# A change to a kernel

A Trainium2 kernel in raw Bass. Each change is traced through the code before it is run; then its result is given, and at the end why.

## The inputs

The reference program's inputs, by name, type and shape:

~~~text
x: float32 [16, 256, 256]
ctx_2048: float32 [16, 256, 512]
mask_BxS2_if0: int32 [16, 256]
mask_BxS2_fk1: float32 [16, 256]
g_xattn: float32 [2]
g_ffn: float32 [2]
L0_xattn_W_in: float32 [256, 256]
L0_xattn_b_in: float32 [256]
L0_xattn_g_res: float32 [256]
L0_xattn_g_init: float32 [512]
L0_ffn_cn_w1: float32 [256, 256]
L0_ffn_cn_b1: float32 [256]
L0_ffn_cn_w2: float32 [256, 128]
L0_ffn_cn_b2: float32 [128]
L0_ffn_cn_w3: float32 [128, 64]
L0_ffn_cn_b3: float32 [64]
L0_ffn_cn_w4: float32 [64, 1]
L0_ffn_cn_b4: float32 [1]
L0_ffn_gc_w1: float32 [256, 128]
L0_ffn_gc_b1: float32 [128]
L0_ffn_gc_w2: float32 [128, 64]
L0_ffn_gc_b2: float32 [64]
L0_ffn_gc_w3: float32 [64, 1]
L0_ffn_gc_b3: float32 [1]
L0_ffn_adaptive_range: float32 [1]
L1_xattn_W_src: float32 [512, 512]
L1_xattn_b_src: float32 [512]
L1_xattn_W_tgt: float32 [256, 256]
L1_xattn_b_tgt: float32 [256]
L1_xattn_W_out: float32 [256, 512]
L1_xattn_b_out: float32 [256]
L1_ffn_U1: float32 [256, 64]
L1_ffn_V1: float32 [64, 1024]
L1_ffn_b1: float32 [1024]
L1_ffn_U2: float32 [1024, 64]
L1_ffn_V2: float32 [64, 256]
L1_ffn_b2: float32 [256]
~~~

## The kernel

This version passes the check below. Parts that the changes do not touch are left out, as marked.

~~~python
import math
from contextlib import ExitStack
import numpy as np
import concourse.bass as bass
from concourse import mybir
F32 = mybir.dt.float32
I32 = mybir.dt.int32
BF16 = mybir.dt.bfloat16
ALU = mybir.AluOpType
ACT = mybir.ActivationFunctionType
P = 128
B, S, D, DC = 16, 256, 256, 512
TILES = B * S // P
TS = S // P
DK = D // P
FK = DC // P
GROUP = 512
GT = GROUP // P
NG = B * S // GROUP
HEADS, HD = 8, 32
QH = 4
F = 1024
RANK = 64
CYCLES = 3
LN_EPS = 1e-5
RMS_EPS = 1e-5
LOGP = -0.001
DT = -math.log(-math.expm1(LOGP))
SCALE = 1.0 / math.sqrt(HD)
MASKED = -1e30
def need(eng, sem, count):
    if isinstance(count, int) and count <= 0:
        return
    eng.wait_ge(sem, count)
def need_alone(eng, sem, count, passed):
    if isinstance(count, int):
        return need(eng, sem, count)
    eng.wait_ge(sem, count)
    eng.sem_inc(passed, 1)
def over_pairs(eng, n, body):
    body(0, 0)
    body(1, 1)
    with eng.Fori(1, n // 2 - 1) as i:
        body(2 * i, 0)
        body(2 * i + 1, 1)
    body(n - 2, 0)
    body(n - 1, 1)
def beyond(b, n):
    return isinstance(b, int) and b >= n
def is_last(b, n):
    return isinstance(b, int) and b == n - 1
def is_first(b):
    return isinstance(b, int) and b == 0
def build(nc, x, ctx_in, lens, mask, g_xattn, g_ffn, w_in, b_in, g_res, g_init,
          cn_w1, cn_b1, cn_w2, cn_b2, cn_w3, cn_b3, cn_w4, cn_b4,
# ... lines 56 to 60 left out
    with ExitStack() as whole:
        def sb(name, shape, dt=F32, stack=whole):
            return stack.enter_context(nc.sbuf_tensor(name, shape, dt))
        def sem(name):
            return whole.enter_context(nc.semaphore(name))
        bank = [whole.enter_context(nc.psum_tensor(f"bank{i}", [P, 512], F32)) for i in range(8)]
# ... lines 67 to 118 left out
        n_st = sb("n_st", [P, TS, 6])
        n_mv = [sb(f"n_mv{s}", [P, TS, 2]) for s in range(2)]
        n_tmp = [sb(f"n_tmp{s}", [P, TS]) for s in range(2)]
        with ExitStack() as st:
            lens_i = sb("lens_i", [B, S], I32, st)
# ... lines 124 to 204 left out
        a_z_ok, a_e_ok, a_mT_ok, a_out_ps, a_xb, a_x1 = (sem("a_" + n) for n in (
            "lag_ready", "decay_ready", "mix_ready", "out_in_psum", "bias_added", "x_updated"))
        a_nbn, a_nstat, a_npre, a_next = (sem("a_" + n) for n in (
            "next_bn", "next_moments", "next_chain", "next_stats_ready"))
        b_xn_ok, b_xT_ps, b_o_ok = sem("b_xn_ready"), sem("b_xnT_in_psum"), sem("b_state_ready")
# ... lines 210 to 216 left out
        c_ctx_in = [sem(f"c_ctx_in{s}") for s in range(2)]
        c_xn_ok, c_ctxT_ps, c_ctxT_ok, c_xnT_ps, c_xnT_ok = (sem("c_" + n) for n in (
            "xn_ready", "ctxT_in_psum", "ctxT_copied", "xnT_in_psum", "xnT_copied"))
        c_k_ps, c_k_ok, c_q_ps, c_q_ok, c_v_ps, c_vraw, c_v_ok = (sem("c_" + n) for n in (
            "kT_in_psum", "kT_ready", "qT_in_psum", "qT_ready", "v_in_psum", "v_biased", "v_ready"))
        c_neg_ok, c_s_ps, c_mx_ok, c_s_ok, c_p_ok, c_inv_ok, c_pn_ok = (sem("c_" + n) for n in (
# ... lines 223 to 235 left out
        def column(v):
            return v.rearrange("(c p) -> p c", p=P)
        def row_on_all(v):
            return v.partition_broadcast(P)
# ... lines 240 to 275 left out
        WT_BANKS = len(weight_turns) // 4
        def scores_free(eng, b, hg):
            n = QH // 2 * (2 * b + hg)
            need(eng, c_pT_act, n)
            need(eng, c_pT_dve, n)
# ... lines 281 to 284 left out
            def stream_a(b, s):
                need(sp, a_u_ok, b - 1)
                need(sp, a_ssqd, b - 1)
                sp.dma_start(x_sb[:, bass.ds(TS * b, TS), :], x_dram[b]).then_inc(a_x_in[s], 16)
                sp.dma_start(a_ctx[s][:], ctx_dram[b]).then_inc(a_ctx_in[s], 16)
            over_pairs(sp, B, stream_a)
            need(sp, b_next, 2 * NG)
            def stream_c(b, s):
                need(sp, c_ctxT_ps, 2 * (b - 1))
                sp.dma_start(c_ctx[s][:], ctx_dram[b]).then_inc(c_ctx_in[s], 16)
            over_pairs(sp, B, stream_c)
            def store(n, s):
                need(sp, d_y_ok, 2 * (n + 1))
                sp.dma_start(out_dram[n], x_sb[:, bass.ds(GT * n, GT), :]
                             .rearrange("p (c k) d -> p c k d", k=TS)).then_inc(d_stored, 16)
            over_pairs(sp, NG, store)
            sp.wait_ge(d_stored, 16 * NG)
        @block.gpsimd
        def _(pool):
            nc.gpsimd.memset(ident[:], 0.0).then_inc(s_zero, 1)
            pool.wait_ge(s_zero, 1)
            nc.gpsimd.affine_select(out=ident[:], in_=ident[:], compare_op=ALU.not_equal, fill=1.0,
                                    base=0, pattern=[[-1, P]], channel_multiplier=1).then_inc(s_const, 1)
            nc.gpsimd.iota(iota_row[:], pattern=[[1, S]], base=0, channel_multiplier=0,
                           allow_small_or_imprecise_dtypes=True).then_inc(s_const, 1)
            nc.gpsimd.iota(q_col[:], pattern=[[P, TS]], base=0, channel_multiplier=1,
                           allow_small_or_imprecise_dtypes=True).then_inc(s_const, 1)
            nc.gpsimd.memset(neg_half[:], -0.5).then_inc(s_const, 1)
            pool.wait_ge(s_const, 4)
            def next_stats(b, s, tiles, mv, tmp, nstat, npre, nnext, count):
                need_alone(pool, nstat, count, s_passed)
                nc.gpsimd.tensor_scalar(tmp[:], mv[:, :, 1], LN_EPS, None, ALU.add).then_inc(npre, 1)
                nc.gpsimd.tensor_copy(mu[:, bass.ds(tiles * b, tiles)], mv[:, :, 0]).then_inc(nnext, 1)
                need(pool, npre, count)
                nc.gpsimd.tensor_tensor(rstd[:, bass.ds(tiles * b, tiles)], tmp[:],
                                        neg_half[:, 0:tiles], ALU.pow).then_inc(nnext, 1)
            def scales_a(b, s):
                need(pool, a_stat, b + 1)
                need(pool, a_xs_ok, b - 1)
                need_alone(pool, a_u_ok, b - 1, s_passed)
                nc.gpsimd.tensor_scalar(a_tmp[s][:, 0:TS], a_mv[s][:, :, 1], 1.0 + RMS_EPS,
                                        RMS_EPS * LN_EPS, ALU.mult, ALU.add).then_inc(a_pre, 1)
                need_alone(pool, a_ssqd, b + 1, s_passed)
                nc.gpsimd.tensor_scalar(a_tmp[s][:, TS:2 * TS], a_ssq[s][:], 1.0 / DC, RMS_EPS,
                                        ALU.mult, ALU.add).then_inc(a_pre, 1)
                need(pool, a_pre, 2 * b + 2)
                nc.gpsimd.tensor_tensor(a_scl[s][:], a_tmp[s][:], neg_half[:], ALU.pow).then_inc(a_scale, 1)
            def bias_a(b):
                need(pool, a_xs_ok, b + 1)
                xb = x_sb[:, bass.ds(TS * b, TS), :]
                nc.gpsimd.tensor_tensor(xb, xb, bin_b[:].unsqueeze(1).to_broadcast([P, TS, D]),
                                        ALU.add).then_inc(a_xb, 1)
            pool.wait_ge(s_scaled, 3)
            scales_a(0, 0)
            scales_a(1, 1)
            bias_a(0)
            def body_a(b, s):
                if not beyond(b + 2, B):
                    scales_a(b + 2, s)
                if not is_last(b, B):
                    bias_a(b + 1)
                next_stats(b, s, TS, n_mv[s], n_tmp[s], a_nstat, a_npre, a_next, b + 1)
            over_pairs(pool, B, body_a)
            for half in range(2):
                for g in range(4):
                    n = 4 * half + g
                    next_stats(n, g % 2, GT, b_mv[g % 2], b_tmp[g % 2], b_nstat, b_npre, b_next, n + 1)
            def bias_c(b):
                need(pool, c_xn_ok, b + 1)
                xb = x_sb[:, bass.ds(TS * b, TS), :]
                nc.gpsimd.tensor_tensor(xb, xb, bout_b[:].unsqueeze(1).to_broadcast([P, TS, D]),
                                        ALU.add).then_inc(c_xb, 1)
            def body_c(b, s):
                if not is_last(b, B):
                    bias_c(b + 1)
                if not is_first(b):
                    next_stats(b - 1, 1 - s, TS, n_mv[1 - s], n_tmp[1 - s], c_nstat, c_npre, c_next, b)
            bias_c(0)
            over_pairs(pool, B, body_c)
            next_stats(B - 1, 1, TS, n_mv[1], n_tmp[1], c_nstat, c_npre, c_next, B)
            def bias_d(n, s):
                need(pool, d_xn_ok, n + 1)
                xb = x_sb[:, bass.ds(GT * n, GT), :]
                nc.gpsimd.tensor_tensor(xb, xb, b2_b[:].unsqueeze(1).to_broadcast([P, GT, D]),
                                        ALU.add).then_inc(d_xb, 1)
            over_pairs(pool, NG, bias_d)
        @block.scalar
        def _(act):
            for dst, src in loads_a:
                act.dma_start(dst, src, allow_slow_non_contiguous=True).then_inc(s_wa, 16)
            for dst, src in loads_c:
                act.dma_start(dst, src, allow_slow_non_contiguous=True).then_inc(s_wc, 16)
            for dst, src in loads_b:
                act.dma_start(dst, src, allow_slow_non_contiguous=True).then_inc(s_wb, 16)
            for dst, src in loads_d:
                act.dma_start(dst, src, allow_slow_non_contiguous=True).then_inc(s_wd, 16)
            act.wait_ge(s_wa, 16 * len(loads_a))
            nc.scalar.activation(gates[:], gates_raw[:], ACT.Tanh).then_inc(s_gate, 1)
            act.wait_ge(s_winT_ps, 1)
            for c in range(DK):
                op = nc.scalar.activation(winT[:, c, :], bank[6][:, c * D:(c + 1) * D], ACT.Copy,
                                          scale=gres_col[:, c:c + 1])
            op.then_inc(s_winT, 1)
            for t in range(WT_BANKS):
                raw, _, f, turned = weight_turns[4 * t]
                act.wait_ge(s_wT_ps, t + 1)
                rows = 512 // turned.shape[2]
                nc.scalar.copy(turned[:, f:f + rows, :],
                               bank[4 + t % 2][:].rearrange("p (f o) -> p f o", f=rows)).then_inc(s_wT, 1)
            def decays_a(b, s):
                need(act, a_ctx_in[s], 8 * (b - s) + 16)
                need(act, a_scale, b - 1)
                for k in range(TS):
                    op = nc.scalar.activation(a_junk[s][k][:], a_ctx[s][:, k, :], ACT.Square,
                                              accum_out=a_ssq[s][:, k:k + 1])
                op.then_inc(a_ssqd, 1)
                need(act, a_z_ok, b + 1)
                need(act, a_mT_ok, b - 1)
                nc.scalar.activation(a_e[s][:], a_z[s][:], ACT.Exp, scale=-DT).then_inc(a_e_ok, 1)
            def turned_a(b, s):
                need(act, a_xsT_ps, b + 1)
                need(act, a_out_ps, b - 1)
                nc.scalar.copy(a_xsT[s][:].rearrange("p c t -> p (c t)"), bank[s][:]).then_inc(a_xsT_ok, 1)
            def body_a(b, s):
                if not beyond(b + 2, B):
                    decays_a(b + 2, s)
                if not is_last(b, B):
                    turned_a(b + 1, 1 - s)
# ... lines 413 to 415 left out
            over_pairs(act, B, body_a)
            act.wait_ge(a_nstat, B)
            act.wait_ge(s_wb, 16 * len(loads_b))
            def gelus(layer, g, count):
# ... lines 420 to 426 left out
                elif layer == 3:
                    op = nc.scalar.activation(b_h3[g][:], src[1][0:D // 4, :], ACT.Gelu, bias=cb3[:])
                else:
                    op = nc.scalar.activation(b_tt[g][:], src[0][:], ACT.Tanh, bias=cb4[:], scale=0.5)
                op.then_inc(b_ok[layer - 1], 1)
# ... lines 432 to 439 left out
                                ACT.Copy, accum_out=b_sum[:, c, 2 * g + q:2 * g + q + 1])
                    op.then_inc(b_o_ok, 1)
                cyc = CYCLES * half
                for layer in range(1, 5):
                    for g in range(4):
                        gelus(layer, g, 4 * cyc + g + 1)
                        if layer == 1 and g == 3:
                            act.wait_ge(b_gps, 3 * half + 1)
                            nc.scalar.activation(b_g1[:], bank[1][:, 0:8], ACT.Gelu, bias=gb1[:],
                                                 scale=1.0 / S).then_inc(b_gok, 1)
                        if layer == 2 and g == 1:
                            act.wait_ge(b_gps, 3 * half + 2)
                            nc.scalar.activation(b_g2[:], bank[3][0:D // 4, 0:8], ACT.Gelu,
                                                 bias=gb2[:]).then_inc(b_gok, 1)
                        if layer == 2 and g == 3:
                            act.wait_ge(b_gps, 3 * half + 3)
                            nc.scalar.activation(b_gt[:], bank[5][:, 0:8], ACT.Tanh, bias=gb3[:],
                                                 scale=0.5).then_inc(b_gok, 1)
                with act.Fori(1, CYCLES) as c:
                    for layer in range(1, 5):
                        for g in range(4):
                            gelus(layer, g, 4 * (c + cyc) + g + 1)
            act.wait_ge(b_nstat, NG)
            act.wait_ge(s_wc, 16 * len(loads_c))
            def ctxT_c(b, s):
                for h in range(2):
                    need(act, c_ctxT_ps, 2 * b + h + 1)
                    need(act, c_v_ps, b - 1)
                    nc.scalar.copy(c_ctxT[s][:, 2 * h:2 * h + 2, :].rearrange("p c t -> p (c t)"),
                                   bank[4 + h][:]).then_inc(c_ctxT_ok, 1)
            def xnT_c(b, s):
                need(act, c_xnT_ps, b + 1)
                need(act, c_out_ps, b - 1)
                nc.scalar.copy(c_xnT[s][:].rearrange("p c t -> p (c t)"), bank[5][:]).then_inc(c_xnT_ok, 1)
            def exps_c(b, hg, tc):
                n = 2 * b + hg
                need(act, c_s_ok, TS * n + tc + 1)
                need(act, c_pT_ps, QH * (n - 1))
                for j in range(QH):
                    op = nc.scalar.activation(c_p[hg][:, tc, j, :], c_s[hg][:, tc, j, :], ACT.Exp,
                                              bias=c_nmx[hg][:, tc, j:j + 1], scale=SCALE,
                                              accum_out=c_sum[hg][:, tc, j:j + 1])
                op.then_inc(c_p_ok, 1)
            def probsT_c(b, hg):
                n = 2 * b + hg
                for j in range(0, QH, 2):
                    need(act, c_pT_ps, QH * n + j + 1)
                    need(act, c_up_ps, n - 1)
                    nc.scalar.copy(c_pT[hg][:, j, :], bank[j][:]).then_inc(c_pT_act, 1)
            def update_c(b, s, hg):
                need(act, c_up_ps, 2 * b + hg + 1)
                need(act, c_out_ps, b - 1)
                nc.scalar.copy(c_upT[s][:, hg, :], bank[6][:, hg * S:(hg + 1) * S]).then_inc(c_up_ok, 1)
            def body_c(b, s):
                last, first = is_last(b, B), is_first(b)
                if not last:
                    ctxT_c(b + 1, 1 - s)
                exps_c(b, 0, 0)
                exps_c(b, 0, 1)
                if not first:
                    probsT_c(b - 1, 1)
                    update_c(b - 1, 1 - s, 1)
                exps_c(b, 1, 0)
                if not last:
                    xnT_c(b + 1, 1 - s)
                exps_c(b, 1, 1)
                probsT_c(b, 0)
                update_c(b, s, 0)
            ctxT_c(0, 0)
            xnT_c(0, 0)
            over_pairs(act, B, body_c)
            probsT_c(B - 1, 1)
            update_c(B - 1, 1, 1)
            act.wait_ge(c_nstat, B)
            act.wait_ge(s_wd, 16 * len(loads_d))
            def xnT_d(n, s):
                need(act, d_xT_ps, n + 1)
                need(act, d_p_ps, n - 1)
                for c in range(DK):
                    op = nc.scalar.copy(d_xnT[s][:, c, :], bank[4 + c][:])
                op.then_inc(d_xT_ok, 1)
            def hidden_d(n, j):
                m = 4 * n + j
                need(act, d_h_ps, m + 1)
                need(act, d_q_ps, m - 1)
                for e in range(2):
                    op = nc.scalar.activation(d_h[j % 2][:, e, :], bank[2 * (j % 2) + e][:],
                                              ACT.Gelu_apprx_tanh, bias=b1_col[:, 2 * j + e:2 * j + e + 1])
                op.then_inc(d_h_ok, 1)
            def body_d(n, s):
                hidden_d(n, 0)
                hidden_d(n, 1)
                if not is_last(n, NG):
                    xnT_d(n + 1, 1 - s)
                hidden_d(n, 2)
                hidden_d(n, 3)
            xnT_d(0, 0)
            over_pairs(act, NG, body_d)
        @block.tensor
        def _(pe):
            mm = nc.tensor.matmul
            pe.wait_ge(s_const, 4)
            pe.wait_ge(s_bchain, 4)
            for k in range(TS):
                op = nc.tensor.transpose(bank[0][:, k * B:(k + 1) * B], bound[:, k * P:(k + 1) * P],
                                         ident[0:B, 0:B])
            op.then_inc(s_boundT_ps, 1)
            pe.wait_ge(s_wa, 16 * len(loads_a))
            for c in range(DK):
                for o in range(DK):
                    op = nc.tensor.transpose(bank[6][:, c * D + o * P:c * D + (o + 1) * P],
                                             win_raw[:, o, c * P:(c + 1) * P], ident[:])
            op.then_inc(s_winT_ps, 1)
            def count(b, s):
                need(pe, s_hit, b + 1)
                need(pe, s_plug, 2 * (b - 1) - 1)
                for k in range(TS):
                    op = mm(bank[2 + s][:, 0:S], ones_bf[:], hit[s][k][:], start=k == 0, stop=k == TS - 1)
                op.then_inc(s_cnt, 1)
            over_pairs(pe, B, count)
            pe.wait_ge(s_wc, 16 * len(loads_c))
            for t in range(WT_BANKS):
                need(pe, s_wT, t - 1)
                for q in range(4):
                    raw, o, f, _ = weight_turns[4 * t + q]
                    op = nc.tensor.transpose(bank[4 + t % 2][:, q * P:(q + 1) * P],
# ... lines 566 to 569 left out
            def turn_a(b, s):
                need(pe, a_xs_ok, b + 1)
                need(pe, a_xsT_ok, b - 1)
                for c in range(DK):
                    for k in range(TS):
                        op = nc.tensor.transpose(bank[s][:, c * S + k * P:c * S + (k + 1) * P],
                                                 a_xs[s][:, k, c * P:(c + 1) * P], ident[:])
                op.then_inc(a_xsT_ps, 1)
# ... lines 578 to 590 left out
            def body_a(b, s):
                if not is_last(b, B):
                    turn_a(b + 1, 1 - s)
                mix_a(b, s)
# ... lines 595 to 599 left out
            def layer_b(layer, g, count):
# ... lines 601 to 610 left out
                elif layer == 3:
                    pe.wait_ge(b_ok[1], count)
                    op = mm(hi[0:D // 4, :], cw3[:], b_h2[g][:], start=True, stop=True)
                else:
                    pe.wait_ge(b_ok[2], count)
                    op = mm(lo[:], cw4[:], b_h3[g][:], start=True, stop=True)
                op.then_inc(b_ps[layer - 1], 1)
            def global_b(step):
                if step == 0:
                    for c in range(DK):
                        op = mm(bank[1][:, 0:8], gw1[:, c, :], b_sum[:, c, :], start=c == 0, stop=c == DK - 1)
                elif step == 1:
                    op = mm(bank[3][0:D // 4, 0:8], gw2[:], b_g1[:], start=True, stop=True)
                else:
                    op = mm(bank[5][:, 0:8], gw3[:], b_g2[:], start=True, stop=True)
                op.then_inc(b_gps, 1)
            for half in range(2):
                for g in range(4):
                    pe.wait_ge(b_xn_ok, 4 * half + g + 1)
                    need(pe, b_x2, 4 * (half - 1) + g + 1)
                    for c in range(DK):
                        for k in range(GT):
                            op = nc.tensor.transpose(bank[2 * g + c][:, k * P:(k + 1) * P],
                                                     b_xn[g][:, k, c * P:(c + 1) * P], ident[:])
                    op.then_inc(b_xT_ps, 1)
                cyc = CYCLES * half
                for layer in range(1, 5):
                    for g in range(4):
                        if layer == 1:
                            pe.wait_ge(b_o_ok, 4 * half + g + 1)
                        layer_b(layer, g, 4 * cyc + g + 1)
                        if layer == 1 and g == 3:
                            pe.wait_ge(b_ok[0], 4 * cyc + 1)
                            global_b(0)
                        if layer == 2 and g == 1:
                            pe.wait_ge(b_gok, 3 * half + 1)
                            global_b(1)
                        if layer == 2 and g == 3:
                            pe.wait_ge(b_gok, 3 * half + 2)
                            global_b(2)
                            pe.wait_ge(b_gok, 3 * half + 3)
                with pe.Fori(1, CYCLES) as c:
                    for layer in range(1, 5):
                        for g in range(4):
                            if layer == 1:
                                pe.wait_ge(b_upd, 4 * (c + cyc - 1) + g + 1)
                            layer_b(layer, g, 4 * (c + cyc) + g + 1)
                for g in range(4):
                    pe.wait_ge(b_upd, 4 * (cyc + CYCLES - 1) + g + 1)
                    for k in range(GT):
                        for c in range(DK):
                            op = nc.tensor.transpose(
                                bank[2 * g + k // 2][:, (k % 2) * D + c * P:(k % 2) * D + (c + 1) * P],
                                b_o[g][:, c, k * P:(k + 1) * P], ident[:])
                    op.then_inc(b_back, 1)
            pe.wait_ge(b_x2, NG)
            def ctxT_c(b, s):
                need(pe, c_ctx_in[s], 8 * (b - s) + 16)
                for h in range(2):
                    need(pe, (c_v_ok, c_q_ok)[h], b)
                    for c in range(2):
                        for k in range(TS):
                            f = 2 * h + c
                            op = nc.tensor.transpose(bank[4 + h][:, c * S + k * P:c * S + (k + 1) * P],
                                                     c_ctx[s][:, k, f * P:(f + 1) * P], ident[:])
                    op.then_inc(c_ctxT_ps, 1)
            def k_c(b, s):
                need(pe, c_ctxT_ok, 2 * b + 2)
                for m in range(DK):
                    for f in range(FK):
                        op = mm(bank[4][:, m * S:(m + 1) * S], wsrcT[:, f, m * P:(m + 1) * P],
                                c_ctxT[s][:, f, :], start=f == 0, stop=f == FK - 1)
                op.then_inc(c_k_ps, 1)
            def xnT_c(b, s):
                need(pe, c_xn_ok, b + 1)
                need(pe, c_ctxT_ok, 2 * b + 2)
                for c in range(DK):
                    for k in range(TS):
                        op = nc.tensor.transpose(bank[5][:, c * S + k * P:c * S + (k + 1) * P],
                                                 c_xn[s][:, k, c * P:(c + 1) * P], ident[:])
                op.then_inc(c_xnT_ps, 1)
            def v_c(b, s):
                need(pe, c_k_ok, b + 1)
                for k in range(TS):
                    for f in range(FK):
                        op = mm(bank[4][:, k * D:(k + 1) * D], c_ctxT[s][:, f, k * P:(k + 1) * P],
                                wsrcT[:, f, D:2 * D], start=f == 0, stop=f == FK - 1)
                op.then_inc(c_v_ps, 1)
            def q_c(b, s):
                need(pe, c_xnT_ok, b + 1)
                for m in range(DK):
                    for c in range(DK):
                        op = mm(bank[5][:, m * S:(m + 1) * S], wtgtT[:, c, m * P:(m + 1) * P],
                                c_xnT[s][:, c, :], start=c == 0, stop=c == DK - 1)
                op.then_inc(c_q_ps, 1)
            def scores_c(b, s, hg):
                need(pe, c_q_ok, b + 1)
                need(pe, c_k_ok, b + 1)
                scores_free(pe, b, hg - 1)
                need(pe, c_s_ok, TS * (2 * b + hg))
                for tc in range(TS):
                    for j in range(QH):
                        rows = slice(j * HD, (j + 1) * HD)
                        op = mm(bank[j][:, tc * S:(tc + 1) * S], c_qT[s][rows, hg, tc * P:(tc + 1) * P],
                                c_kT[s][rows, hg, :], start=True, stop=True)
                op.then_inc(c_s_ps, 1)
            def probsT_c(b, hg):
                need(pe, c_pn_ok, 2 * b + hg + 1)
                n = 2 * b + hg + 2
                need(pe, c_s_ok, TS * (min(n, 2 * B) if isinstance(n, int) else n))
                for j in range(QH):
                    for q in range(TS):
                        for tc in range(TS):
                            op = nc.tensor.transpose(
                                bank[j][:, q * S + tc * P:q * S + (tc + 1) * P],
                                c_p[hg][:, tc, j, q * P:(q + 1) * P], ident[:])
                    op.then_inc(c_pT_ps, 1)
            def update_c(b, s, hg):
                scores_free(pe, b, hg + 1)
                need(pe, c_v_ok, b + 1)
                need(pe, c_up_ok, 2 * b + hg)
                for q in range(TS):
                    for j in range(QH):
                        h = QH * hg + j
                        op = mm(bank[6][j * HD:(j + 1) * HD, hg * S:(hg + 1) * S],
                                c_v[s][:, q, h * HD:(h + 1) * HD], c_pT[hg][:, j, q * S:(q + 1) * S],
                                start=q == 0, stop=q == TS - 1)
                op.then_inc(c_up_ps, 1)
            def out_c(b, s):
                need(pe, c_up_ok, 2 * b + 2)
                need(pe, c_x3, b)
                for k in range(TS):
                    for f in range(2 * DK):
                        src = c_xnT[s][:, f, :] if f < DK else c_upT[s][:, f - DK, :]
                        op = mm(bank[7][:, k * D:(k + 1) * D], src[:, k * P:(k + 1) * P], woutT[:, f, :],
                                start=f == 0, stop=f == 2 * DK - 1)
                op.then_inc(c_out_ps, 1)
            def body_c(b, s):
                last, first = is_last(b, B), is_first(b)
                scores_c(b, s, 0)
                if not last:
                    ctxT_c(b + 1, 1 - s)
                    k_c(b + 1, 1 - s)
                if not first:
                    probsT_c(b - 1, 1)
                if not last:
                    v_c(b + 1, 1 - s)
                if not first:
                    update_c(b - 1, 1 - s, 1)
                scores_c(b, s, 1)
                if not first:
                    out_c(b - 1, 1 - s)
                if not last:
                    xnT_c(b + 1, 1 - s)
                probsT_c(b, 0)
                if not last:
                    q_c(b + 1, 1 - s)
                update_c(b, s, 0)
            ctxT_c(0, 0)
            k_c(0, 0)
            xnT_c(0, 0)
            v_c(0, 0)
            q_c(0, 0)
            over_pairs(pe, B, body_c)
            probsT_c(B - 1, 1)
            update_c(B - 1, 1, 1)
            out_c(B - 1, 1)
            pe.wait_ge(s_wd, 16 * len(loads_d))
            pe.wait_ge(c_x3, B)
            def xnT_d(n, s):
                need(pe, d_xn_ok, n + 1)
                need(pe, d_p_ok, n)
                for c in range(DK):
                    for k in range(GT):
                        op = nc.tensor.transpose(bank[4 + c][:, k * P:(k + 1) * P],
                                                 d_xn[s][:, k, c * P:(c + 1) * P], ident[:])
                op.then_inc(d_xT_ps, 1)
            def lowrank_d(n, s):
                need(pe, d_xT_ok, n + 1)
                for c in range(DK):
                    op = mm(bank[4][:], u1_sb[:, c, :], d_xnT[s][:, c, :], start=c == 0, stop=c == DK - 1)
                op.then_inc(d_p_ps, 1)
            def hidden_d(n, s, j):
                need(pe, d_p_ok, n + 1)
                need(pe, d_h_ok, 4 * n + j - 1)
                for e in range(2):
                    rows = slice(e * RANK, (e + 1) * RANK)
                    op = mm(bank[2 * (j % 2) + e][:], v1_sb[rows, j, :], d_pT[s][rows, :],
                            start=True, stop=True)
                op.then_inc(d_h_ps, 1)
            def second_d(n, s, j):
                need(pe, d_h_ok, 4 * n + j + 1)
                need(pe, d_q_ok, n)
                for e in range(2):
                    op = mm(bank[6][e * RANK:(e + 1) * RANK, :], u2_sb[:, 2 * j + e, :],
                            d_h[j % 2][:, e, :], start=j == 0, stop=j == 3)
                op.then_inc(d_q_ps, 1)
            def out_d(n, s, half):
                need(pe, d_q_ok, n + 1)
                need(pe, d_y_ok, 2 * n + half)
                for k in range(2):
                    t = 2 * half + k
                    op = mm(bank[7][:, k * D:(k + 1) * D], d_qT[s][:, t * P:(t + 1) * P], v2_sb[:],
                            start=True, stop=True)
                op.then_inc(d_y_ps, 1)
            def body_d(n, s):
                first, last = is_first(n), is_last(n, NG)
                hidden_d(n, s, 0)
                hidden_d(n, s, 1)
                if not last:
                    xnT_d(n + 1, 1 - s)
                if not first:
                    out_d(n - 1, 1 - s, 0)
                second_d(n, s, 0)
                hidden_d(n, s, 2)
                second_d(n, s, 1)
                hidden_d(n, s, 3)
                if not last:
                    lowrank_d(n + 1, 1 - s)
                if not first:
# ... lines 831 to 839 left out
        def _(dve):
# ... lines 841 to 858 left out
            def hits(b, s):
                need(dve, s_cnt, b - 1)
                for k in range(TS):
                    op = v.tensor_scalar(hit[s][k][:], iota_row[:], boundT[:, k, bass.ds(b, 1)], None,
                                         ALU.is_equal)
                op.then_inc(s_hit, 1)
            def plugs(b, s):
                need(dve, s_cnt, b + 1)
                v.tensor_scalar(bmask[s][:], bank[2 + s][:, 0:S], 1.0, None, ALU.min).then_inc(s_plug, 1)
                need(dve, s_plug, 2 * b + 1)
                v.tensor_tensor_scan(plug1[s][:], ones_full[:], bmask[s][:], 0.0, ALU.mult, ALU.add)\
                    .then_inc(s_plug, 1)
                need(dve, s_plug, 2 * b + 2)
                v.tensor_scalar(plug_b[:, b, :], plug1[s][:], -1.0, 0.0, ALU.add, ALU.max)
            def body_plug(b, s):
                if not is_last(b, B):
                    hits(b + 1, 1 - s)
                plugs(b, s)
# ... lines 877 to 883 left out
            v.tensor_scalar(b2_b[:], b2_b[:], gates[:, 3:4], None, ALU.mult).then_inc(s_scaled, 1)
            dve.wait_ge(s_scaled, 3)
            def next_moments(b, s, nbn, nstat, nnext, x_ok):
                need_alone(dve, x_ok, b + 1, s_passed)
                for k in range(TS):
                    op = v.bn_stats(n_st[:, k, :], x_sb[:, bass.ds(TS * b + k, 1), :].rearrange("p o d -> p (o d)"))
                op.then_inc(nbn, 1)
                need(dve, nbn, b + 1)
                need_alone(dve, nnext, 2 * (b - 1), s_passed)
                for k in range(TS):
                    op = v.bn_aggr(n_mv[s][:, k, :], n_st[:, k, :])
                op.then_inc(nstat, 1)
            def moments_a(b, s):
                need_alone(dve, a_x_in[s], 8 * (b - s) + 16, s_passed)
                for k in range(TS):
                    op = v.bn_stats(a_st[s][:, k, :], x_sb[:, bass.ds(TS * b + k, 1), :].rearrange("p o d -> p (o d)"))
                op.then_inc(a_bn, 1)
                need(dve, a_e_ok, b - 1)
                for q in range(TS):
                    op = v.tensor_scalar(a_z[s][:, q, :], plug_b[:, bass.ds(b, 1), :].rearrange("p o t -> p (o t)"),
                                         q_col[:, q:q + 1], -1.0, ALU.subtract, ALU.max)
                op.then_inc(a_z_ok, 1)
                need(dve, a_bn, b + 1)
                need_alone(dve, a_scale, b - 1, s_passed)
                for k in range(TS):
                    op = v.bn_aggr(a_mv[s][:, k, :], a_st[s][:, k, :])
                op.then_inc(a_stat, 1)
            def operands_a(b, s):
                need(dve, a_stat, b + 1)
                need(dve, a_scale, b + 1)
                need(dve, a_xsT_ps, b - 1)
                for k in range(TS):
                    op = v.tensor_scalar(a_xs[s][:, k, :], x_sb[:, bass.ds(TS * b + k, 1), :].rearrange("p o d -> p (o d)"),
                                         a_mv[s][:, k, 0:1], a_scl[s][:, k:k + 1], ALU.subtract, ALU.mult)
                op.then_inc(a_xs_ok, 1)
                need(dve, a_ctx_in[s], 8 * (b - s) + 16)
                need(dve, a_out_ps, b - 1)
                for k in range(TS):
                    op = v.scalar_tensor_tensor(a_u[s][:, k, :], a_ctx[s][:, k, 0:D],
                                                a_scl[s][:, TS + k:TS + k + 1], ginit_b[:], ALU.mult, ALU.mult)
                op.then_inc(a_u_ok, 1)
                need(dve, a_e_ok, b + 1)
                v.scalar_tensor_tensor(a_mT[s][:].rearrange("p q t -> p (q t)"),
                                       a_e[s][:].rearrange("p q t -> p (q t)"), 1.5,
                                       a_e[s][:].rearrange("p q t -> p (q t)"), ALU.is_le, ALU.mult)\
                    .then_inc(a_mT_ok, 1)
            def finish_a(b, s):
                need(dve, a_out_ps, b + 1)
                need(dve, a_xb, b + 1)
                xb = x_sb[:, bass.ds(TS * b, TS), :].rearrange("p k d -> p (k d)")
                v.scalar_tensor_tensor(xb, bank[2 + s][:], gates[:, 0:1], xb, ALU.mult, ALU.add).then_inc(a_x1, 1)
                next_moments(b, s, a_nbn, a_nstat, a_next, a_x1)
            def body_a(b, s):
                if not beyond(b + 2, B):
                    moments_a(b + 2, s)
                if not is_last(b, B):
                    operands_a(b + 1, 1 - s)
                finish_a(b, s)
            moments_a(0, 0)
            moments_a(1, 1)
            operands_a(0, 0)
            over_pairs(dve, B, body_a)
            dve.wait_ge(a_next, 2 * B)
            dve.wait_ge(s_wb, 16 * len(loads_b))
            v.tensor_copy(cw4[:], cw4_col[:].to_broadcast([D // 4, P])).then_inc(s_vconst, 1)
            v.tensor_copy(gw3[:], gw3_col[:].to_broadcast([D // 4, P])).then_inc(s_vconst, 1)
            v.tensor_scalar(cb4[:], cb4[:], 0.5, None, ALU.mult).then_inc(s_vconst, 1)
            v.tensor_scalar(gb3[:], gb3[:], 0.5, None, ALU.mult)
            v.tensor_scalar(k_tt[:], arange[:], sgn[:], 0.3, ALU.mult, ALU.mult).then_inc(s_vconst, 1)
            v.tensor_scalar(k_gt[:], arange[:], sgn[:], 0.7, ALU.mult, ALU.mult).then_inc(s_vconst, 1)
            v.tensor_scalar(k_one[:], sgn[:], 0.1, None, ALU.mult).then_inc(s_vconst, 1)
            dve.wait_ge(s_vconst, 8)
            def cycle_b(n, g):
                dve.wait_ge(b_ok[3], n + 1)
                for q in range(2):
                    tq = b_tt[g][:, q * S:(q + 1) * S]
                    op = v.tensor_scalar(tq, tq, k_tt[:], b_kb[:, 2 * g + q:2 * g + q + 1], ALU.mult, ALU.add)
                op.then_inc(b_mid, 1)
                dve.wait_ge(b_mid, 2 * n + 1)
                need(dve, b_upd, n)
                v.tensor_tensor(b_t0[:], b_tt[g][:], b_o[g][:, 1, :], ALU.mult)
                v.tensor_tensor(b_t1[:], b_tt[g][:], b_o[g][:, 0, :], ALU.mult).then_inc(b_mid, 1)
                dve.wait_ge(b_mid, 2 * n + 2)
                v.tensor_tensor(b_o[g][:, 0, :], b_o[g][:, 0, :], b_t0[:], ALU.add)
                v.tensor_tensor(b_o[g][:, 1, :], b_o[g][:, 1, :], b_t1[:], ALU.subtract).then_inc(b_upd, 1)
            def xn_b(half):
                for g in range(4):
                    n = 4 * half + g
                    need(dve, b_xT_ps, n - 3)
                    for k in range(GT):
                        t = GT * n + k
                        op = v.tensor_scalar(b_xn[g][:, k, :], x_sb[:, t, :], mu[:, t:t + 1], rstd[:, t:t + 1],
                                             ALU.subtract, ALU.mult)
                    op.then_inc(b_xn_ok, 1)
            def moments_b(half):
                for g in range(4):
                    n = 4 * half + g
                    dve.wait_ge(b_x2, n + 1)
                    need(dve, b_nstat, n)
                    for k in range(GT):
                        op = v.bn_stats(b_st[:, k, :], x_sb[:, GT * n + k, :])
                    op.then_inc(b_nbn, 1)
                    dve.wait_ge(b_nbn, n + 1)
                    need(dve, b_next, 2 * (n - 1))
                    for k in range(GT):
                        op = v.bn_aggr(b_mv[g % 2][:, k, :], b_st[:, k, :])
                    op.then_inc(b_nstat, 1)
            xn_b(0)
            for half in range(2):
                cyc = CYCLES * half
                dve.wait_ge(b_gok, 3 * half + 3)
                v.tensor_scalar(b_kb[:], b_gt[:], k_gt[:], k_one[:], ALU.mult, ALU.add).then_inc(b_kbok, 1)
                dve.wait_ge(b_kbok, half + 1)
                for g in range(4):
                    cycle_b(4 * cyc + g, g)
                if half == 0:
                    xn_b(1)
                else:
                    moments_b(0)
                with dve.Fori(1, CYCLES) as c:
# ... lines 1004 to 1015 left out
            def xn_c(b, s):
                need(dve, c_xnT_ps, b - 1)
                for k in range(TS):
                    op = v.tensor_scalar(c_xn[s][:, k, :], x_sb[:, bass.ds(TS * b + k, 1), :].rearrange("p o d -> p (o d)"),
                                         mu[:, bass.ds(TS * b + k, 1)], rstd[:, bass.ds(TS * b + k, 1)],
                                         ALU.subtract, ALU.mult)
                op.then_inc(c_xn_ok, 1)
            def neg_c(b, s):
                v.tensor_scalar(c_neg[s][:], mask_b[:, bass.ds(b, 1), :].rearrange("p o t -> p (o t)"), 0.0, MASKED,
                                ALU.is_equal, ALU.mult).then_inc(c_neg_ok, 1)
            def biased(dst, src_bank, col, b, ps, ok):
                need(dve, ps, b + 1)
                for m in range(DK):
                    op = v.scalar_tensor_tensor(dst[:, m, :], src_bank[:, m * S:(m + 1) * S], col[:, m:m + 1],
                                                mask_b[:, bass.ds(b, 1), :].rearrange("p o t -> p (o t)"),
                                                ALU.add, ALU.mult)
                op.then_inc(ok, 1)
            def v_c(b, s):
                need(dve, c_v_ps, b + 1)
                v.tensor_tensor(c_vb[:], bank[4][:].rearrange("p (k d) -> p k d", k=TS),
                                bv_b[:].unsqueeze(1).to_broadcast([P, TS, D]), ALU.add).then_inc(c_vraw, 1)
                need(dve, c_vraw, b + 1)
                need(dve, c_up_ps, 2 * (b - 1))
                for k in range(TS):
                    op = v.tensor_scalar(c_v[s][:, k, :], c_vb[:, k, :],
                                         mask_col[:, bass.ds(b, 1), k], None, ALU.mult)
                op.then_inc(c_v_ok, 1)
            def maxima_c(b, s, hg):
                n = 2 * b + hg
# ... lines 1045 to 1056 left out
            def normalise_c(b, hg):
                n = 2 * b + hg
                need(dve, c_p_ok, TS * n + TS)
                v.reciprocal(c_inv[hg][:], c_sum[hg][:]).then_inc(c_inv_ok, 1)
                need(dve, c_inv_ok, n + 1)
                for tc in range(TS):
                    for j in range(QH):
                        pr = c_p[hg][:, tc, j, :]
                        op = v.tensor_scalar(pr, pr, c_inv[hg][:, tc, j:j + 1], None, ALU.mult)
                op.then_inc(c_pn_ok, 1)
            def probsT_c(b, hg):
                n = 2 * b + hg
                for j in range(1, QH, 2):
                    need(dve, c_pT_ps, QH * n + j + 1)
                    need(dve, c_up_ps, n - 1)
                    v.tensor_copy(c_pT[hg][:, j, :], bank[j][:]).then_inc(c_pT_dve, 1)
            def finish_c(b, s):
                need(dve, c_out_ps, b + 1)
                need(dve, c_xb, b + 1)
                xb = x_sb[:, bass.ds(TS * b, TS), :].rearrange("p k d -> p (k d)")
                v.scalar_tensor_tensor(xb, bank[7][:], gates[:, 2:3], xb, ALU.mult, ALU.add).then_inc(c_x3, 1)
                next_moments(b, s, c_nbn, c_nstat, c_next, c_x3)
            def body_c(b, s):
                last, first = is_last(b, B), is_first(b)
                maxima_c(b, s, 0)
                if not last:
                    biased(c_kT[1 - s], bank[4], bk_col, b + 1, c_k_ps, c_k_ok)
                    xn_c(b + 1, 1 - s)
                    neg_c(b + 1, 1 - s)
                if not first:
                    probsT_c(b - 1, 1)
                normalise_c(b, 0)
                if not last:
                    v_c(b + 1, 1 - s)
                maxima_c(b, s, 1)
                if not first:
                    finish_c(b - 1, 1 - s)
                probsT_c(b, 0)
                if not last:
                    biased(c_qT[1 - s], bank[5], bq_col, b + 1, c_q_ps, c_q_ok)
                normalise_c(b, 1)
            xn_c(0, 0)
            neg_c(0, 0)
            biased(c_kT[0], bank[4], bk_col, 0, c_k_ps, c_k_ok)
            v_c(0, 0)
            biased(c_qT[0], bank[5], bq_col, 0, c_q_ps, c_q_ok)
            over_pairs(dve, B, body_c)
            probsT_c(B - 1, 1)
            finish_c(B - 1, 1)
            dve.wait_ge(c_next, 2 * B)
            def xn_d(n, s):
                need(dve, d_xT_ps, n - 1)
                for k in range(GT):
                    t = bass.ds(GT * n + k, 1)
                    op = v.tensor_scalar(d_xn[s][:, k, :], x_sb[:, t, :].rearrange("p o d -> p (o d)"),
                                         mu[:, t], rstd[:, t], ALU.subtract, ALU.mult)
                op.then_inc(d_xn_ok, 1)
            def lowrank_d(n, s):
                need(dve, d_p_ps, n + 1)
                need(dve, d_h_ps, 4 * (n - 1))
                v.tensor_copy(d_pT[s][:], bank[4][:]).then_inc(d_p_ok, 1)
            def second_d(n, s):
                need(dve, d_q_ps, 4 * n + 4)
                need(dve, d_y_ps, 2 * (n - 1))
                v.tensor_copy(d_qT[s][:], bank[6][:]).then_inc(d_q_ok, 1)
            def out_d(n, half):
                need(dve, d_y_ps, 2 * n + half + 1)
                need(dve, d_xb, n + 1)
                xh = x_sb[:, bass.ds(GT * n + 2 * half, 2), :].rearrange("p k d -> p (k d)")
                v.scalar_tensor_tensor(xh, bank[7][:], gates[:, 3:4], xh, ALU.mult, ALU.add).then_inc(d_y_ok, 1)
            def body_d(n, s):
                first, last = is_first(n), is_last(n, NG)
                if not last:
                    xn_d(n + 1, 1 - s)
                if not first:
                    out_d(n - 1, 0)
                if not last:
                    lowrank_d(n + 1, 1 - s)
                if not first:
                    out_d(n - 1, 1)
                second_d(n, s)
# ... lines 1138 to 1142 left out
INPUTS = ["x", "ctx_2048", "mask_BxS2_if0", "mask_BxS2_fk1", "g_xattn", "g_ffn",
# ... lines 1144 to 1150 left out
def kernel(**inputs):
# ... lines 1152 to 1155 left out
    for name in INPUTS:
        a = np.ascontiguousarray(inputs[name])
        arrays[f"in_{name}"] = a
        args.append(nc.dram_tensor(f"in_{name}", a.shape, mybir.dt.from_np(a.dtype), kind="ExternalInput").ap())
    args.append(nc.dram_tensor("out_x", (B, S, D), F32, kind="ExternalOutput").ap())
# ... lines 1161 to 1164 left out
~~~

## The check

Each version is built for the chip and then run in the instruction-level simulator with its race detector on. The run must end, and the outputs must be finite and agree with the reference within bounds. A version can fail by a data race, a semaphore race, a deadlock, NaN or inf, wrong values, a read of memory that it has not written, or a refusal by the build. The simulator fills memory that was never written with NaN and refuses most reads of bytes that still belong to an earlier tile. The race detector takes semaphore waits and drains, with what follows from them, as order. Queue order serves between TensorE's matmuls and transposes, except in the row-tile case below; on another engine it does not order a compute instruction's write after an earlier compute instruction's read, whatever the distance. It also counts as data races, when nothing orders them, two engines on one PSUM bank and 32-partition quadrant, reads included; two matmuls from different row tiles of one tiling mode into one bank and quadrant; and two Pool instructions in which different Q7 cores both read or both write the same 16 partitions, the cores being counted from each operand's start partition. A wait on an engine's compute instruction covers its earlier compute instructions. Most reads of SBUF or PSUM bytes last written under another tensor's name are refused, padding included.

## Change 1, to the kernel above

~~~diff
--- before.py
+++ after.py
@@ -341,10 +341,12 @@
             def body_a(b, s):
                 if not beyond(b + 2, B):
                     scales_a(b + 2, s)
+                if not is_first(b):
+                    next_stats(b - 1, 1 - s, TS, n_mv[1 - s], n_tmp[1 - s], a_nstat, a_npre, a_next, b)
                 if not is_last(b, B):
                     bias_a(b + 1)
-                next_stats(b, s, TS, n_mv[s], n_tmp[s], a_nstat, a_npre, a_next, b + 1)
             over_pairs(pool, B, body_a)
+            next_stats(B - 1, 1, TS, n_mv[1], n_tmp[1], a_nstat, a_npre, a_next, B)
             for half in range(2):
                 for g in range(4):
                     n = 4 * half + g
@@ -492,13 +494,13 @@
                 nc.scalar.copy(c_upT[s][:, hg, :], bank[6][:, hg * S:(hg + 1) * S]).then_inc(c_up_ok, 1)
             def body_c(b, s):
                 last, first = is_last(b, B), is_first(b)
-                if not last:
-                    ctxT_c(b + 1, 1 - s)
                 exps_c(b, 0, 0)
                 exps_c(b, 0, 1)
                 if not first:
                     probsT_c(b - 1, 1)
                     update_c(b - 1, 1 - s, 1)
+                if not beyond(b + 2, B):
+                    ctxT_c(b + 2, s)
                 exps_c(b, 1, 0)
                 if not last:
                     xnT_c(b + 1, 1 - s)
@@ -507,6 +509,7 @@
                 update_c(b, s, 0)
             ctxT_c(0, 0)
             xnT_c(0, 0)
+            ctxT_c(1, 1)
             over_pairs(act, B, body_c)
             probsT_c(B - 1, 1)
             update_c(B - 1, 1, 1)
@@ -667,7 +670,7 @@
             def ctxT_c(b, s):
                 need(pe, c_ctx_in[s], 8 * (b - s) + 16)
                 for h in range(2):
-                    need(pe, (c_v_ok, c_q_ok)[h], b)
+                    need(pe, (c_v_ok, c_q_ok)[h], b - h if not isinstance(b, int) or b > 1 else b)
                     for c in range(2):
                         for k in range(TS):
                             f = 2 * h + c
@@ -681,9 +684,9 @@
                         op = mm(bank[4][:, m * S:(m + 1) * S], wsrcT[:, f, m * P:(m + 1) * P],
                                 c_ctxT[s][:, f, :], start=f == 0, stop=f == FK - 1)
                 op.then_inc(c_k_ps, 1)
-            def xnT_c(b, s):
+            def xnT_c(b, s, ctx_turned):
                 need(pe, c_xn_ok, b + 1)
-                need(pe, c_ctxT_ok, 2 * b + 2)
+                need(pe, c_ctxT_ok, 2 * ctx_turned)
                 for c in range(DK):
                     for k in range(TS):
                         op = nc.tensor.transpose(bank[5][:, c * S + k * P:c * S + (k + 1) * P],
@@ -749,7 +752,6 @@
                 last, first = is_last(b, B), is_first(b)
                 scores_c(b, s, 0)
                 if not last:
-                    ctxT_c(b + 1, 1 - s)
                     k_c(b + 1, 1 - s)
                 if not first:
                     probsT_c(b - 1, 1)
@@ -758,19 +760,22 @@
                 if not first:
                     update_c(b - 1, 1 - s, 1)
                 scores_c(b, s, 1)
+                if not beyond(b + 2, B):
+                    ctxT_c(b + 2, s)
                 if not first:
                     out_c(b - 1, 1 - s)
                 if not last:
-                    xnT_c(b + 1, 1 - s)
+                    xnT_c(b + 1, 1 - s, B if beyond(b + 3, B) else b + 3)
                 probsT_c(b, 0)
                 if not last:
                     q_c(b + 1, 1 - s)
                 update_c(b, s, 0)
             ctxT_c(0, 0)
             k_c(0, 0)
-            xnT_c(0, 0)
+            xnT_c(0, 0, 1)
             v_c(0, 0)
             q_c(0, 0)
+            ctxT_c(1, 1)
             over_pairs(pe, B, body_c)
             probsT_c(B - 1, 1)
             update_c(B - 1, 1, 1)
@@ -936,13 +941,15 @@
             def body_a(b, s):
                 if not beyond(b + 2, B):
                     moments_a(b + 2, s)
+                if not is_first(b):
+                    finish_a(b - 1, 1 - s)
                 if not is_last(b, B):
                     operands_a(b + 1, 1 - s)
-                finish_a(b, s)
             moments_a(0, 0)
             moments_a(1, 1)
             operands_a(0, 0)
             over_pairs(dve, B, body_a)
+            finish_a(B - 1, 1)
             dve.wait_ge(a_next, 2 * B)
             dve.wait_ge(s_wb, 16 * len(loads_b))
             v.tensor_copy(cw4[:], cw4_col[:].to_broadcast([D // 4, P])).then_inc(s_vconst, 1)
~~~

### Trace

1. Hunks, in order.
- Pool `body_a`: `next_stats` goes from batch b to b-1, between `scales_a(b + 2)` and `bias_a(b + 1)`; a tail call handles B-1. Touches n_mv, n_tmp, mu, rstd, a_nstat, a_npre, a_next.
- ACT `body_c`: `ctxT_c(b+1)` at the head becomes `ctxT_c(b+2, s)` after `update_c(b-1)`; prologue gains `ctxT_c(1, 1)`. Touches banks 4 and 5, c_ctxT, c_ctxT_ok.
- PE `ctxT_c`: the h=1 wait becomes c_q_ok >= b-1 for b > 1.
- PE `xnT_c`: takes `ctx_turned`, waits c_ctxT_ok >= 2*ctx_turned.
- PE `body_c`: ctxT moves after `scores_c(b, s, 1)`, two batches ahead; prologue gains `ctxT_c(1, 1)`.
- DVE `body_a`: `finish_a(b-1)` sits between `moments_a(b+2)` and `operands_a(b+1)`; tail `finish_a(B-1, 1)`.

2. Phase A progress, first trips. DVE issues moments 0, 1, operands 0, then body 0: `moments_a(2)` (a_e_ok >= 1, a_scale >= 1) and `operands_a(1)` (a_scale >= 2). Pool has scales 0, 1 and bias 0 in its prologue, so a_scale reaches 2. SP's third load needs a_u_ok >= 1, given by operands 0. DVE body 1 runs moments 3, then `finish_a(0)`: a_out_ps >= 1, a_xb >= 1, both from work already enabled. Pool body 1: scales 3 (a_stat >= 4, a_xs_ok >= 2), then `next_stats(0)` with a_nstat >= 1, then bias 2 (a_xs_ok >= 3).

3. Middle trip b=6: can DVE and Pool wait on each other? DVE: moments 8 needs a_scale >= 7 (Pool body 4); finish 5 needs a_xb >= 6 (bias 5, Pool body 4) and a_next >= 2*(5-1) = 8 (next_stats 3, Pool body 4); operands 7 needs a_scale >= 8 (scales 7, Pool body 5). Pool body 5 needs a_stat >= 8, a_nstat >= 5 and a_xs_ok >= 7, all from DVE bodies up to 5. No cycle. Operands 7 already waited a_out_ps >= 6, so finish 5 adds no new PE dependency.

4. Last trips. DVE body 14: finish 13, operands 15; body 15: finish 14 only; tail finish 15 needs a_xb >= 16 (bias 15, Pool body 14) and a_next >= 28 (next_stats 13, Pool body 14). Pool's tail makes a_next 32, which `dve.wait_ge(a_next, 2 * B)` reads. In the Fori, b starts at 2, so 2*(b-2) is 0 at least. Counts agree.

5. What went with the moved finish? Earlier, `moments_a(b+2)` ran behind finish b-1, whose a_x1 wait also covered `operands_a(b)` reading a_mv[s]. Now does `bn_aggr` into a_mv[s] race with that read, as DVE queue order is not enough? Before it stands `need(dve, a_bn, b + 1)`, here a_bn >= b+3, met by a `bn_stats` issued on DVE after operands b. A wait on an instruction covers its earlier ones, so operands b has finished. Pool's read of a_mv is held by a_scale >= b+1.

6. a_st[s] is written by `bn_stats` of b+2; its reader, `bn_aggr` of b, is covered by a_stat >= b+1 inside operands b. a_z[s] is held by a_e_ok >= b+1. n_st: each `next_moments` waits a_x1 of its own finish, later in DVE than the previous `bn_aggr`, so the reuse is ordered. n_mv[s] is held by a_next >= 2*(b-1).

7. PSUM banks 2 and 3: `mix_a` is partly left out. Its operands for batch b come from `operands_a(b)`, which DVE issues in body b-1 after `finish_a(b-2)`; a wait on them covers that bank read. A wait on a_x1 >= b-1 is equally reachable. x_sb of b-1 is written only after a_xb >= b, and bias waited a_xs_ok.

8. Pool reuse. a_tmp[s] at scales b+2: a_stat >= b+3 implies that moments b+2 saw a_scale >= b+1, so the old pow is done. a_scl[s]: a_xs_ok and a_u_ok >= b+1. n_tmp[1-s] in `next_stats(b-1)`: a_nstat >= b implies a_next >= 2*(b-2), past next_stats b-3. All operands start at partition 0, so each core stays on its own partitions.

9. Phase C prologue. PE: ctxT 0, k 0, xnT 0 (c_ctxT_ok >= 2), v 0, q 0, then `ctxT_c(1, 1)`: b=1 is not > 1, so c_v_ok >= 1 and c_q_ok >= 1, and c_ctx_in[1] >= 16. Bank 4 held v 0 and bank 5 held q 0; both have been read by DVE. ACT matches: ctxT 0, xnT 0, ctxT 1.

10. Body 0. PE: scores, k 1 (c_ctxT_ok >= 4), v 1 (c_k_ok >= 2), scores, ctxT 2: c_ctx_in[0] >= 32, c_v_ok >= 2, and c_q_ok >= 1. Is the lowered q count too weak for bank 5? The last contents are ctxT 1's second half, not q 1; ACT's copy of it was awaited by k 1's c_ctxT_ok >= 4. q 0 is covered by c_q_ok >= 1. Demanding 2 would be circular, as q 1 comes later.

11. Then `xnT_c(1, 1, 3)` waits c_ctxT_ok >= 6, so ACT has read ctxT 2 from bank 5 before xnT overwrites it. For b=7: ctxT 9 needs c_v_ok >= 9 (v 8, just issued) and c_q_ok >= 8 (q 7); xnT 8 needs 20 = copies of ctxT 0 to 9. b=13 in the Fori: ctxT 15, xnT 14 needs 32. b=14: no ctxT, ctx_turned 16, wait 32, already met.

12. Body 14 lost ctxT and with it its c_q_ok wait: does xnT 15 overwrite bank 5 while DVE reads q 14? `scores_c(14, 0, 0)` has `need(pe, c_q_ok, b + 1)`, i.e. 15, earlier on PE. Covered.

13. Bank 4: k b+1 writes after ctxT b+1, which had waited c_v_ok >= b+1, and after c_ctxT_ok >= 2*b+4. So removing the wait at the head of the PE body loses nothing. The Trainium skill treats two engines on one bank and quadrant as a collision; these waits keep ACT, DVE and PE apart.

14. c_ctxT[s] for b+2: readers k b and v b; ACT waits c_v_ps >= b+1. c_ctx[s] reload waits c_ctxT_ps >= 2*(b-1), the whole turn of b-2. Semaphore c_ctx_in is met by one load at a time.

15. Phase C deadlock, middle b. ACT at ctxT b+2 waits for PE past scores(b,1): that needs c_pT counts for probsT(b-1,1) (ACT did it earlier, DVE before normalise) and c_s_ok from maxima(b,0). ctxT needs DVE v b+1, behind normalise(b,0), which needs exps(b,0), earlier on ACT; its c_up_ps >= 2b is PE's update(b-1,1), ahead of ctxT. PE `out_c(b-1)` needs c_up_ok >= 2b, done by ACT before its ctxT. xnT b+1 then needs only that copy and c_xn_ok. No cycle.

16. Removed ACT waits at the body head: exps(b,0) keeps c_pT_ps >= QH*(n-1), which through c_pn_ok covers c_p and c_sum readers.

17. Weighing: no fault was found. The riskiest new access is the transpose of ctxT b+2 into bank 5 with the lower c_q_ok count: that count, c_q_ok >= b+1, still covers DVE's read of q b, in body 0 k's `need(pe, c_ctxT_ok, 2 * b + 2)` covers ACT's copy of ctxT 1, and the new xnT count guards the later overwrite; next is a_mv's rewrite, closed by a_bn. The forecast is that the version passes.

Verdict before the run: it passes the check (chance of passing: 88 in 100).

### Result

The version passed the check.

## Why change 1 passed

A near version failed with a data race:

~~~text
PsumBankConflict: PSUM bank conflict (core 0): DVE READ(bank5) and the earlier PE WRITE(bank5) both use PSUM bank 5, partitions 0-31, and nothing orders them: the earlier instruction is PE instruction #626 and engine DVE is only synchronized with PE instructions through #618.
Prior Instruction I-2144 :  PE Matmult out=[dt.float32@bank5_set+384:[[512, 128], [1, 128]]] in=[dt.float32@ident_set:[[128, 128], [1, 128]], dt.float32@c_ctx1_set+896:[[1024, 128], [1, 128]]] start_tensor_calc=True stop_tensor_calc=True is_transpose=True tile_size=(128, 128) tile_position=(0, 0)  update:S[c_ctxT_in_psum]++1
[cut]
~~~

From that version to this one:

~~~diff
--- before.py
+++ after.py
@@ -671,5 +671,5 @@
                 need(pe, c_ctx_in[s], 8 * (b - s) + 16)
                 for h in range(2):
-                    need(pe, (c_v_ok, c_q_ok)[h], b - h)
+                    need(pe, (c_v_ok, c_q_ok)[h], b - h if not isinstance(b, int) or b > 1 else b)
                     for c in range(2):
                         for k in range(TS):
~~~

The easiest place to break is the new prologue call `ctxT_c(1, 1)` on PE, issued straight after `q_c(0, 0)`. Its h=1 half overwrites bank 5 while DVE's `biased(c_qT[0], bank[5], ...)` may still be reading q 0. With b=1, the line `b - h if not isinstance(b, int) or b > 1 else b` gives `c_q_ok >= 1`, so the transposes follow that read.

The near version used plain `b - h`, which is 0 here, and `need` returns without a wait when `count <= 0`. The remaining `c_v_ok >= 1` does not help: DVE issues `v_c(0, 0)` before the q read. The message fits: the PE write is to bank5 from c_ctx1, and DVE is synchronized only through #618. ctxT 1 has 8 transposes, so #626 as its last makes #618 likely q 0's last matmul. The DVE instruction itself is cut, so c_qT[0]'s read is likely.

For b >= 2 the smaller count is enough: `scores_c(b - 2, s, 0)` already waited `c_q_ok >= b - 1`. Demanding b would need q b-1, which PE issues later.

The rule comes from the message and the stated check; the PSUM skill page likewise makes two engines on one bank and quadrant a collision.

On a chip. No chip run of this version is shown, and a pass in the simulator leaves that open.

The trace in hindsight. The forecast was right. Step 9 decided it: it works out `c_q_ok >= 1` for the prologue turn, exactly the wait whose absence the near run reports. Steps 10 to 12 close bank 5 for the later trips. Step 7 rested partly on `mix_a`, of which only the call is printed, its definition being left out; the passing run raises no fault there. The pass also settles, for the simulator, the doubts about deadlock in steps 3 and 15 and about the a_mv rewrite in step 5.

To carry over. When a PSUM producer is hoisted a batch ahead and its wait count lowered to match, evaluate the count for each prologue call: a count that falls to 0 drops the wait while the bank's previous contents may still be unread.
